# A change to a kernel

A Trainium2 kernel in Tile. Each change is traced through the code before it is run; then its result is given, and at the end why.

## The inputs

The reference program's inputs, by name, type and shape:

~~~text
x: float32 [4, 96, 64, 64]
L0_conv_ln_g: float32 [2, 96]
L0_conv_ln_b: float32 [2, 96]
L0_conv_in_w: float32 [2, 96, 384]
L0_conv_conv_w: float32 [2, 192, 4]
L0_conv_conv_b: float32 [2, 192]
L0_conv_xproj_w: float32 [2, 192, 38]
L0_conv_dt_w: float32 [2, 6, 192]
L0_conv_dt_b: float32 [2, 192]
L0_conv_A_log: float32 [2, 192, 16]
L0_conv_Dp: float32 [2, 192]
L0_conv_out_w: float32 [2, 192, 96]
L0_conv_gp_w: float32 [96, 96]
L0_conv_gp_b: float32 [96]
L0_conv_fus_w: float32 [96, 192]
L0_conv_fus_b: float32 [96]
L0_conv_bn_g: float32 [96]
L0_conv_bn_b: float32 [96]
L1_conv_in_w_a: float32 [192, 96]
L1_conv_conv_w_a: float32 [96, 1, 3, 3]
L1_conv_conv_b_a: float32 [96]
L1_conv_xproj_w_a: float32 [4, 22, 96]
L1_conv_dt_w_a: float32 [4, 96, 6]
L1_conv_dt_b_a: float32 [4, 96]
L1_conv_A_logs_a: float32 [384, 8]
L1_conv_Ds_a: float32 [384]
L1_conv_ln_g_a: float32 [96]
L1_conv_ln_b_a: float32 [96]
L1_conv_out_w_a: float32 [96, 96]
L1_conv_in_w_b: float32 [192, 96]
L1_conv_conv_w_b: float32 [96, 1, 3, 3]
L1_conv_conv_b_b: float32 [96]
L1_conv_xproj_w_b: float32 [4, 22, 96]
L1_conv_dt_w_b: float32 [4, 96, 6]
L1_conv_dt_b_b: float32 [4, 96]
L1_conv_A_logs_b: float32 [384, 8]
L1_conv_Ds_b: float32 [384]
L1_conv_ln_g_b: float32 [96]
L1_conv_ln_b_b: float32 [96]
L1_conv_out_w_b: float32 [96, 96]
L2_attn_w1: float32 [192, 96]
L2_attn_bn1_gamma: float32 [192]
L2_attn_bn1_beta: float32 [192]
L2_attn_bn1_mean: float32 [192]
L2_attn_bn1_var: float32 [192]
L2_attn_r: float32 [192, 192]
L2_attn_i: float32 [192, 192]
L2_attn_rb: float32 [192]
L2_attn_ib: float32 [192]
L2_attn_w2: float32 [96, 192]
L2_attn_bn2_gamma: float32 [96]
L2_attn_bn2_beta: float32 [96]
L2_attn_bn2_mean: float32 [96]
L2_attn_bn2_var: float32 [96]
L2_ffn_W1: float32 [384, 96]
L2_ffn_b1: float32 [384]
L2_ffn_W2: float32 [96, 384]
L2_ffn_b2: float32 [96]
L3_attn_Wqkv: float32 [96, 288]
L3_attn_bqkv: float32 [288]
L3_attn_Wff: float32 [96, 96]
L3_attn_bff: float32 [96]
L3_ffn_W1: float32 [384, 96]
L3_ffn_b1: float32 [384]
L3_ffn_W2: float32 [96, 384]
L3_ffn_b2: float32 [96]
~~~

## The kernel

This version passes the check below. Parts that the changes do not touch are left out, as marked.

~~~python
from contextlib import ExitStack, contextmanager
from heapq import heappop, heappush
from itertools import chain, islice
import numpy as np
import concourse.bass as bass
import concourse.tile as tile
from concourse import mybir
from concourse._compat import with_exitstack
F32 = mybir.dt.float32
BF16 = mybir.dt.bfloat16
F16 = mybir.dt.float16
F8 = mybir.dt.float8e5
AF = mybir.ActivationFunctionType
ALU = mybir.AluOpType
PSUM = bass.MemoryType.PSUM
DRAM = bass.MemoryType.DRAM
NB, C, HW, L = 4, 96, 64, 4096
T, W = 1024, 512
NT, NW = L // T, L // W
DIN, NS0, RK = 192, 16, 6
NS1, NDIR = 8, 4
HID = 192
NF = 64
NHEAD, HD = 6, 16
FF = 384
EPS = 1e-5
def in_psum(index):
    return index % 3 != 2
def shape_constants():
# ... lines 30 to 59 left out
    out["c_selq"] = np.tile(sel, (2, 1, 1))
# ... lines 61 to 86 left out
    def cols(a):
        return np.asarray(a).reshape(-1, C).T
    def halves(a):
        return np.asarray(a).reshape(-1, 2, C).transpose(2, 0, 1).reshape(C, -1)
# ... lines 91 to 97 left out
    def both(n, f):
        return np.concatenate([f(w[q + n + x]) for x in s], 1)
# ... lines 100 to 114 left out
    def split(a):
        q = a[..., 128:, :]
        return np.stack([a[..., :128, :], np.concatenate([q, q], -2)], -2)
# ... lines 118 to 131 left out
    xq = np.stack([w[q + "xproj_w" + x] for x in s], 0)
# ... lines 133 to 152 left out
class Work:
    def __init__(self, steps, count, due):
        self.steps, self.count, self.due = steps, count, due
        self.taken, self.since, self.done = 0, None, False
    def step(self):
        if not self.done:
            weight = next(self.steps, self)
            self.done = weight is self
            self.taken += 1 if self.done else weight or 1
    def pace(self, now):
        if self.since is None:
            self.since = now
        while not self.done and self.taken * (self.due - self.since) < self.count * (now - self.since + 1):
            self.step()
    def finish(self):
        while not self.done:
            self.step()
class Region:
    def __init__(self, ap):
        self.name = ap.tensor.name
        if ap.space == DRAM:
            pairs, rows = ap.ap, (0, 0)
            at = ap.offset
        else:
            (width, count), pairs = ap.ap[0], ap.ap[1:]
            rows = (ap.offset // width, ap.offset // width + count - 1)
            at = ap.offset % width
        span = [step * (n - 1) for step, n in pairs]
        self.box = rows + (at + sum(s for s in span if s < 0), at + sum(s for s in span if s > 0))
    def meets(self, o):
        a, b = self.box, o.box
        return a[0] <= b[1] and b[0] <= a[1] and a[2] <= b[3] and b[2] <= a[3]
    def covers(self, o):
        a, b = self.box, o.box
        return a[0] <= b[0] and b[1] <= a[1] and a[2] <= b[2] and b[3] <= a[3]
class Op:
    def __init__(self, index, engine):
        self.index, self.engine = index, engine
        self.calls, self.after, self.then, self.holds = [], set(), [], {}
        self.cost, self.land, self.ready, self.left = 0.0, 0.0, 0.0, 0
        self.table = self.form = None
class Engine:
    def __init__(self, plan, name):
        self._plan, self._name = plan, name
    def __getattr__(self, method):
        return lambda *a, **kw: self._plan.add(self._name, method, a, kw)
class Pool:
    def __init__(self, plan, pool, bufs, free):
        self.plan, self.pool, self.bufs, self.free, self.rings = plan, pool, bufs, free, {}
    def tile(self, shape, dtype, tag=None, name=None, bufs=None):
        tag = tag or name
        ring = self.rings.setdefault(tag, [0, []])
        n = ring[0] % (bufs or self.bufs)
        ring[0] += 1
        if n == len(ring[1]):
            ring[1].append(self.pool.tile(list(self.free.get(tag, shape)), dtype, name="%s_%d" % (tag, n)))
        t = ring[1][n]
        if tag in self.free:
            self.plan.open_tile(t, ring[1])
        if list(t.shape) != list(shape):
            n = 1
            for k in shape[1:]:
                n *= k
            t = t[0:shape[0], 0:n]
            if len(shape) == 3:
                t = t.rearrange("p (a b) -> p a b", b=shape[2])
        return t
class Hold:
    def __init__(self, ring):
        self.ring, self.ops, self.left, self.buffer = ring, [], 0, None
class Plan:
    TABLE = {AF.Exp: "exp", AF.Silu: "silu", AF.Softplus: "softplus"}
    SWITCH, TURN, SYNC = 1283.0, 100.0, 100.0
    def __init__(self, nc, least=180.0):
        self.nc, self.ops, self.seen, self.open, self.least = nc, [], {}, None, least
        self.holds = {}
        self.tensor, self.vector, self.scalar = (Engine(self, n) for n in ("tensor", "vector", "scalar"))
        self.gpsimd, self.sync = Engine(self, "gpsimd"), Engine(self, "sync")
    def pool(self, pool, bufs, free={}):
        return Pool(self, pool, bufs, free)
    def open_tile(self, t, ring):
        self.holds[t.tensor.name] = Hold(ring)
    @contextmanager
    def side_by_side(self, overlap=25.0):
        self.open, self.overlap = Op(len(self.ops), "tensor"), overlap
        yield
        op, self.open = self.open, None
        self.ops.append(op)
    def add(self, engine, method, a, kw):
        op = self.open or Op(len(self.ops), engine)
        assert op.engine == engine, (op.engine, engine)
# ... lines 244 to 271 left out
    def touch(self, op, region, write):
        writes, reads = self.seen.setdefault(region.name, ([], []))
        for old, by in writes + reads if write else writes:
            if by is not op and region.meets(old):
                op.after.add(by)
        if write:
            for old in (writes, reads):
                old[:] = [(r, by) for r, by in old if not region.covers(r) or by is op]
        (writes if write else reads).append((region, op))
    @staticmethod
    def columns(ap):
        n = 1
        for _, k in ap.ap[1:]:
            n *= k
        return n
# ... lines 287 to 310 left out
    def order(self):
# ... lines 312 to 331 left out
        while len(out) < len(self.ops):
            at, name = min(
                (clock[n] if can[n] else max(clock[n], wait[n][0][0]), n) for n in names if can[n] or wait[n]
            )
            while wait[name] and wait[name][0][0] <= at:
# ... lines 337 to 381 left out
    def run(self, tc):
        def placed(v, holds):
            hold = holds.get(v.tensor.name) if isinstance(v, bass.AP) else None
            return bass.AP(hold.buffer.tensor, v.offset, v.ap) if hold else v
        with tc.manual_schedule():
            for op in self.order():
                for method, a, kw in op.calls:
                    a = [placed(v, op.holds) for v in a]
                    kw = {n: placed(v, op.holds) for n, v in kw.items()}
                    getattr(getattr(self.nc, op.engine), method)(*a, **kw)
class Common:
    def __init__(self, ctx, tc, w):
        nc = self.nc = tc.nc
        self.tc = tc
        self.w = w
        cp = self.cp = ctx.enter_context(tc.tile_pool(name="common", bufs=1))
        nc.scalar.preload_act_table_set("exp_and_others")
        self.v96 = self.load(cp, "w_v96")
        self.mean_w = self.load(cp, "c_mean")
        self.center_w = self.load(cp, "c_center")
        self.ident = self.load(cp, "c_ident")
        self.mhalf = cp.tile([128, T // 128], F32, name="mhalf")
        nc.vector.memset(self.mhalf, -0.5)
    def load(self, pool, name):
        src = self.w[name]
        t = pool.tile(list(src.shape), F32, name=name)
        self.nc.sync.dma_start(out=t, in_=src)
        return t
    def vec(self, name, i=0):
        at, n = V96[name]
        return self.v96[:, at + i:at + i + 1]
    def vecs(self, name):
        at, n = V96[name]
        return self.v96[:, at:at + n]
    def rsqrt(self, pool, src, eps, name):
        nc = self.nc
        p, n = src.shape
        ve = pool.tile([p, n], F32, tag=name + "_e", name=name + "_e")
        nc.vector.tensor_scalar(ve, src, eps, None, ALU.add)
        rs = pool.tile([p, n], F32, tag=name, name=name)
        nc.gpsimd.tensor_tensor(rs, ve, self.mhalf[:p, 0:n], ALU.pow)
        return rs
    def layer_norm_steps(self, wk, ps, x, out, tag="mm", bufs=1):
# ... lines 425 to 427 left out
        sq = wk.tile([C, width], F32, tag="ln_sq", name="ln_sq", bufs=bufs)
        n = width // 128
        for at in range(0, width, W):
            cs = slice(at, at + W)
            mps = ps.tile([C, W], F32, tag=tag, name="ln_cent")
# ... lines 433 to 436 left out
        vps = ps.tile([128, n], F32, tag=tag, name="ln_var")
# ... lines 438 to 441 left out
        rs = self.rsqrt(wk, vps, EPS, "ln_rs")
        yield
        for at in range(0, width, W):
            cs = slice(at, at + W)
            rps = ps.tile([C, W], F32, tag=tag, name="ln_rstd")
# ... lines 447 to 453 left out
def split_steps(nc, x, parts, ps):
    p, n = x.shape
    for part in parts[0:2]:
        nc.scalar.copy(part, x)
        yield
        off = ps.tile([p, n], F32, tag="mm", name="off_ps")
        nc.scalar.copy(off, part)
        nc.vector.tensor_tensor(x, x, off, ALU.subtract)
        yield
    nc.scalar.copy(parts[2], x)
    yield
class Turn:
    rev = False
    def in_psum(self, index):
        return in_psum(index)
    def begin(self, q, yps):
        return False
class Unit:
    def __init__(self, turn, q, r, j, index, rows):
        self.turn, self.q, self.r, self.j, self.index, self.rows = turn, q, r, j, index, rows
        self.spread = turn.in_psum(index)
        self.first = index == 0
        self.round = []
        self.last = False
class Scan:
    LOOK = 5
    def __init__(self, k, rep, ps, n_state, red, bufs):
        self.k = k
        self.rep, self.ps, self.red, self.bufs = rep, ps, red, bufs
        self.ns, self.dl = n_state, 128 // n_state
        self.per = 32 // self.dl
        self.yps = None
    @property
    def nc(self):
        return self.k.nc
    def spread_states(self, src):
        return bass.AP(src.tensor, src.offset, [(T, self.ns), (0, self.dl), (1, T)])
    def spread_channels(self, src, j):
        at = src.offset + j * self.dl * T
        if self.ns == NS0:
            return bass.AP(src.tensor, at, [(0, self.ns), (T, self.dl), (1, T)])
        return bass.AP(src.tensor, at, [(T, self.dl), (0, self.ns), (1, T)])
    def units(self, turn, parts):
        out = []
        for q, groups in enumerate(parts):
            for r in range(self.per):
                new = []
                for g, rows in groups:
                    new.append(Unit(turn, q, r, g * self.per + r, len(out) + len(new), rows))
                    new[-1].round = new
                out += new
            out[-1].last = True
        return out
    def load(self, u):
        nc = self.nc
        u.d = self.rep.tile([128, T], F32, tag="sc_d", name="sc_d", bufs=self.bufs[0])
        nc.sync.dma_start(out=u.d, in_=self.spread_channels(u.turn.dd, u.j))
        if not u.spread:
            u.u = self.rep.tile([128, T], F32, tag="sc_u", name="sc_u", bufs=self.bufs[1])
            nc.sync.dma_start(out=u.u, in_=self.spread_channels(u.turn.ud, u.j))
    def decay(self, u):
        if not u.spread:
            u.s = self.ps.tile([128, T], F32, tag="s", name="s_ps", bufs=2)
            self.nc.scalar.activation(u.s, u.d, AF.Exp, scale=u.turn.acol(u.j))
        else:
            self.nc.scalar.activation(u.d, u.d, AF.Exp, scale=u.turn.acol(u.j))
    def inputs(self, u):
        u.s = self.ps.tile([128, T], F32, tag="s", name="s_ps", bufs=2)
        with self.nc.side_by_side(overlap=25.0 if self.halves(u) else 0.0):
            for h, (table, du) in enumerate(u.turn.spread(u)):
                self.nc.tensor.matmul(u.s[:, h * W:(h + 1) * W], table, du, start=True, stop=True)
    def halves(self, u):
        return u.turn.spread(u)[0][1].ap[0][1] <= 64
# ... lines 527 to 540 left out
    def outputs(self, u):
        u.c = self.rep.tile([128, T], F32, tag="sc_h", name="sc_h", bufs=self.bufs[2])
        self.nc.gpsimd.tensor_tensor(u.c, u.h, u.turn.bc[:, 1, :], ALU.mult)
    def reduce(self, us):
# ... lines 545 to 547 left out
        if r == 0:
            self.yps = self.ps.tile([128, T], F32, tag="y", name="y_ps", bufs=1)
# ... lines 550 to 564 left out
            def at(n):
                return units[n] if 0 <= n < len(units) else None
# ... lines 567 to 601 left out
def stage_mamba(ctx: ExitStack, k: Common, x: bass.AP, mid: bass.AP, bn: bass.AP):
    nc, tc = k.nc, k.tc
    wp = ctx.enter_context(tc.tile_pool(name="m_w", bufs=1))
    pl = Plan(nc)
    wk = pl.pool(ctx.enter_context(tc.tile_pool(name="m_wk", bufs=1)), 2)
    rep = pl.pool(ctx.enter_context(tc.tile_pool(name="m_rep", bufs=1)), 4)
    dr = pl.pool(ctx.enter_context(tc.tile_pool(name="m_dr", bufs=1, space=DRAM)), 3)
    ps = pl.pool(ctx.enter_context(tc.tile_pool(name="m_ps", bufs=1, space=PSUM)), 2, {"mm": [128, W]})
    NCH, CP = DIN // 8, 128
# ... lines 611 to 621 left out
    def vec(name, i, q):
        at = (("conv_b", "dt_b", "Dp").index(name) * 2 + i) * 2 + q
        return v128[:, at:at + 1]
    conv_w = wp.tile([C + 1, 2, 4, DIN], F32, name="conv_w0")
    z_w = wp.tile([C + 1, 2, DIN], F32, name="z_w0")
    dp_p = wp.tile([CP, 2, CP], F32, name="dp_p")
    dp_q = wp.tile([CP, 2, 64], F32, name="dp_q")
    with tc.tile_pool(name="m_ld", bufs=1) as ld:
        in_w = k.load(ld, "w_in0")
        taps = ld.tile([C + 1, 2, 4, DIN], F32, name="w_conv0")
        for g in (slice(0, C), slice(C, C + 1)):
            nc.sync.dma_start(out=taps[g], in_=k.w["w_conv0"][g])
        gl = ld.tile([C, C + 1], F32, name="gl")
        for i in range(2):
# ... lines 636 to 641 left out
            pw = ps.tile([C + 1, 2 * DIN], F32, tag="mm", name="in_ps")
# ... lines 643 to 646 left out
    stats = wp.tile([C, NB * L // W, 6], F32, name="bn_stats")
    hns = []
    for i in range(2):
        hn = wp.tile([C + 1, T + 3], F32, name="hn%d" % i)
# ... lines 651 to 654 left out
    def load_part(b, t):
        s = wk.tile([C, T], F32, tag="seq", name="seq", bufs=4)
        nc.sync.dma_start(out=s, in_=x[b, :, t * T:(t + 1) * T])
        if t == 0:
            images[b] = [[], wk.tile([C, L // W, 6], F32, tag="gp_st", name="gp_st"), None]
# ... lines 660 to 666 left out
        mv = wk.tile([C, 2], F32, tag="gp_mv", name="gp_mv")
        nc.vector.bn_aggr(mv, st.rearrange("p a b -> p (a b)"))
        yield
        gps = ps.tile([C, 1], F32, tag="mm", name="gp_ps")
        nc.tensor.matmul(gps, gp_w, mv[:, 0:1], start=True, stop=True)
        gp = wk.tile([C, 1], F32, tag="gp", name="gp")
        nc.scalar.activation(gp, gps, AF.Relu, bias=k.vec("gp_b"))
        yield
        gps2 = ps.tile([C, 1], F32, tag="mm", name="gp_ps2")
        nc.tensor.matmul(gps2, fus_w[:, 1, :], gp, start=True, stop=True)
        gterm = wk.tile([C, 1], F32, tag="gterm", name="gterm")
        nc.vector.tensor_tensor(gterm, gps2, k.vec("fus_b"), ALU.add)
        images[b][2] = gterm
    class Tokens(Turn):
        def __init__(self, n, b, i, t):
            self.n, self.b, self.i, self.t = n, b, i, t
            self.ready = Work(self.prepare(), 18, 0)
            self.over = Work(self.after(), 4, 0)
            self.carry = None
        def acol(self, j):
            return acol[:, self.i, j:j + 1]
        def carries(self, j):
            if self.carry is None:
                self.carry = wk.tile([128, NCH], F32, tag="carry", name="carry")
            return (
                0.0 if self.t == 0 else turns[self.n - 1].carry[:, j:j + 1],
                None if self.t == NT - 1 else self.carry[:, j:j + 1],
            )
        def spread(self, u):
            at = sum(in_psum(n) for n in range(16 if u.q else 0, u.index))
            if u.q == 0:
                return [(selp[:, at, :], self.du[:, h, :]) for h in range(2)]
            halves = (slice(0, 64), slice(64, 128))
            return [(selq[g, at, :], self.du[g, 2, :]) for g in halves]
        def project(self, n, weights, source, store):
            for h in range(2):
                pz = ps.tile([CP, W], F32, tag="mm", name="in_ps")
# ... lines 704 to 709 left out
            pz = ps.tile([CP, W], F32, tag="mm", name="in_ps")
# ... lines 711 to 719 left out
        def contract(self, p, wp_, wq, src, store):
            for h in range(2):
                out = ps.tile([p, W], F32, tag="mm", name="out_ps")
                g = slice(64 * h, 64 * h + 64)
                nc.tensor.matmul(out, wp_, src[:, h, :], start=True, stop=False)
                nc.tensor.matmul(out, wq[g, :], src[g, 2, :], start=False, stop=True)
                store(slice(h * W, (h + 1) * W), out)
        def to_dram(self, src, tag):
            out = dr.tile([DIN, T], F32, tag=tag, name=tag)
            nc.sync.dma_start(out=out[0:CP, :].rearrange("c (h w) -> c h w", w=W), in_=src[:, 0:2, :])
            for h in range(2):
                nc.sync.dma_start(out=out[CP:DIN, h * W:(h + 1) * W], in_=src[64 * h:64 * h + 64, 2, :])
            return out
        def prepare(self):
# ... lines 734 to 743 left out
            xc = self.xc = wk.tile([CP, 3, W], F32, tag="xc", name="xc")
            def biased(out, name):
                return lambda m, pz: nc.scalar.activation(
                    out[:, m, :], pz, AF.Identity, bias=vec(name, i, int(m == 2))
                )
# ... lines 749 to 753 left out
            dbl = wk.tile([CP, T], F32, tag="dbl", name="dbl", bufs=1)
# ... lines 755 to 757 left out
            bcd = dr.tile([2 * NS0, T], F32, tag="bcd", name="bcd")
            nc.sync.dma_start(out=bcd, in_=dbl[0:2 * NS0, :])
            yield
            delta = wk.tile([CP, 3, W], F32, tag="delta", name="delta", bufs=1)
# ... lines 762 to 768 left out
            du = self.du = wk.tile([CP, 3, W], F32, tag="du", name="du")
# ... lines 770 to 773 left out
            self.bc = wk.tile([128, 2, T], F32, tag="bc", name="bc")
# ... lines 775 to 780 left out
            sz = self.sz = wk.tile([CP, 3, W], F32, tag="sz", name="sz")
# ... lines 782 to 786 left out
        def begin(self, q, yps):
            for h in range(2):
                if q == 0:
                    out, g, m, table = yps[:, h * W:(h + 1) * W], slice(0, CP), h, dp_p
                else:
                    g = slice(64 * h, 64 * h + 64)
                    out, m, table = yps[g, 0:W], 2, dp_q
                nc.tensor.matmul(
                    out, table[g, self.i, :], self.xc[g, m, :], start=True, stop=False, skip_group_check=True
                )
            return True
        def end(self, q, yps):
            if q == 0:
                sz, y = self.sz[:, 0:2, :], yps.rearrange("p (h w) -> p h w", w=W)
            else:
                sz, y = self.sz[:, 2, :], yps[:, 0:W]
            nc.vector.tensor_tensor(sz, y, sz, ALU.mult)
        def after(self):
# ... lines 805 to 813 left out
            for at in range(0, T, W):
                cs = slice(at, at + W)
                pf = ps.tile([C, W], F32, tag="mm", name="fus_ps")
                nc.tensor.matmul(pf, fus_w[:, 0, :], s[:, cs], start=True, stop=True)
                o = wk.tile([C, W], F32, tag="fused", name="fused")
# ... lines 819 to 833 left out
    def plan(s):
        out = []
        n, at = divmod(s, size)
        if at == size - 3 and 2 <= n + 2 < len(turns):
            turns[n + 2].ready.due = (n + 2) * size - sc.LOOK
            out.append(turns[n + 2].ready)
        if at == 6 and 1 <= n <= len(turns):
            turns[n - 1].over.due = s + 9
            out.append(turns[n - 1].over)
        return out
# ... lines 844 to 847 left out
    mv = wp.tile([C, 2], F32, name="bn_mv")
    nc.vector.bn_aggr(mv, stats.rearrange("p a b -> p (a b)"))
    rs = k.rsqrt(wp, mv[:, 1:2], EPS, "bn_rs")
    nc.vector.tensor_tensor(bn[:, 0:1], rs, k.vec("bn_g"), ALU.mult)
    sm = wp.tile([C, 1], F32, name="bn_sm")
# ... lines 853 to 857 left out
def stage_ss2d(ctx: ExitStack, k: Common, x: bass.AP, mid: bass.AP, bn: bass.AP, mid2: bass.AP):
    nc, tc = k.nc, k.tc
    wp = ctx.enter_context(tc.tile_pool(name="s_w", bufs=1))
    big = ctx.enter_context(tc.tile_pool(name="s_big", bufs=1))
    pl = Plan(nc)
    big = pl.pool(big, 2)
    wk = pl.pool(ctx.enter_context(tc.tile_pool(name="s_wk", bufs=1)), 2)
    rep = pl.pool(ctx.enter_context(tc.tile_pool(name="s_rep", bufs=1)), 4)
    dr = pl.pool(ctx.enter_context(tc.tile_pool(name="s_dr", bufs=1, space=DRAM)), 3)
    ps = pl.pool(ctx.enter_context(tc.tile_pool(name="s_ps", bufs=1, space=PSUM)), 2, {"mm": [128, W]})
    NCH = C // 16
    PW = HW + 2
# ... lines 870 to 878 left out
    selbc = wp.tile([3 * NS1, 128], BF16, name="selbc")
    sel_in = wk.tile([C, W], F32, tag="szt", name="szt", bufs=1)[0:3 * NS1, 0:128]
    nc.sync.dma_start(out=sel_in, in_=k.w["c_selbc"])
    nc.vector.tensor_copy(selbc, sel_in)
    CD = C + 2 * NS1
    wdt = wp.tile([C, 2, NDIR, CD], F32, name="wdt1")
    nc.sync.dma_start(out=wdt[:, :, :, C:CD], in_=k.w["w_bcs1"])
    dt_b = wp.tile([CD, 2 * NDIR], F32, name="dt_b1")
    nc.vector.memset(dt_b, 0.0)
    nc.vector.tensor_copy(dt_b[0:C, :], k.vecs("s_dt_b"))
    dsum = wp.tile([C, 2], F32, name="dsum")
    tables = []
    for tag, name in (("du", "w_xdt1"), ("xt", "w_dt1")):
        tab = wk.tile([C, T], F32, tag=tag, name=tag, bufs=1)[0:RK, 0:2 * NDIR * C]
# ... lines 893 to 895 left out
    for i in range(2):
        for tap in range(9):
            nc.vector.tensor_tensor(conv_w[:, i, tap, :], conv_w[:, i, tap, :], in_w[:, i, 0:C], ALU.mult)
        for d in range(NDIR):
            pw = ps.tile([C, C], F32, tag="mm", name="wdt_ps")
# ... lines 901 to 905 left out
    xp = wp.tile([C, PW, PW], F32, name="xp")
    nc.gpsimd.memset(xp, 0.0)
    x0d = dr.tile([NB, C, L], F32, name="x0d", bufs=1)
    nc = k.nc = pl
    def rows(r, n):
        return xp[:, 1 + r:1 + r + n, 1:1 + HW]
    class Block:
        def __init__(self, b, i):
            self.b, self.i, self.rows = b, i, 0
            self.ready = None
        def first_input(self):
            b = self.b
            x0 = self.xc = big.tile([C, L], F32, tag="xc", name="xc")
            xr = self.ysum = big.tile([C, L], F32, tag="ysum", name="ysum")
            st = wk.tile([C, L // W, 6], F32, tag="gn_st", name="gn_st", bufs=1)
# ... lines 921 to 932 left out
            mv = wk.tile([C, 2], F32, tag="gn_mv", name="gn_mv")
            nc.vector.bn_aggr(mv, st.rearrange("p a b -> p (a b)"))
            gm_ps = ps.tile([C, 1], F32, tag="mm", name="gm_ps")
            nc.tensor.matmul(gm_ps, group, mv[:, 0:1], start=True, stop=True)
            gm = wk.tile([C, 1], F32, tag="gm", name="gm")
            nc.vector.tensor_copy(gm, gm_ps)
            dm = wk.tile([C, 1], F32, tag="dm", name="dm")
            nc.vector.tensor_tensor(dm, mv[:, 0:1], gm, ALU.subtract)
            gq = wk.tile([C, 1], F32, tag="gq", name="gq")
            nc.vector.scalar_tensor_tensor(gq, dm, dm, mv[:, 1:2], ALU.mult, ALU.add)
            yield
            gv_ps = ps.tile([C, 1], F32, tag="mm", name="gv_ps")
# ... lines 945 to 947 left out
            shift = wk.tile([C, 1], F32, tag="gn_sh", name="gn_sh")
# ... lines 949 to 955 left out
        def prepare(self):
            i = self.i
            if i == 0:
                yield from self.first_input()
            else:
                self.xc = big.tile([C, L], F32, tag="xc", name="xc")
                self.ysum = big.tile([C, L], F32, tag="ysum", name="ysum")
            first = self is blocks[0]
            yield from self.convolve(0, HW // 4 if first else HW)
            yield from self.gates()
            if first:
                yield from self.convolve(HW // 4, HW)
        def convolve(self, r0, r1):
            i, xc = self.i, self.xc
            run = HW // 4 if self is blocks[0] else HW // 2
            for r in range(r0, r1, 8):
                pa = ps.tile([C, W], F32, tag="mm", name="xc_ps")
# ... lines 973 to 983 left out
        def gates(self):
            i, ysum = self.i, self.ysum
            self.szd = dr.tile([C, L], F32, tag="szd", name="szd")
            for r in range(0, HW, 8):
                pz = ps.tile([C, W], F32, tag="mm", name="z_ps")
                nc.tensor.matmul(pz, in_w[:, i, C:2 * C], rows(r, 8), start=True, stop=True)
                nc.scalar.copy(ysum[:, r * HW:(r + 8) * HW], pz)
                yield
                if r % 32 == 24:
                    cs = slice((r - 24) * HW, (r + 8) * HW)
                    nc.scalar.activation(ysum[:, cs], ysum[:, cs], AF.Silu)
                    nc.sync.dma_start(out=self.szd[:, cs], in_=ysum[:, cs])
        def finish(self):
            b, i = self.b, self.i
            for t in range(L // W):
                cs = slice(t * W, (t + 1) * W)
                ys = self.ysum[:, cs]
                sz = wk.tile([C, W], F32, tag="szt", name="szt", bufs=1)
# ... lines 1002 to 1006 left out
                if i == 1:
                    x0 = wk.tile([C, W], F32, tag="x0", name="x0")
                    nc.sync.dma_start(out=x0, in_=x0d[b, :, cs])
                yield
                po = ps.tile([C, W], F32, tag="mm", name="out_ps")
# ... lines 1012 to 1017 left out
    class Tokens(Turn):
        def __init__(self, block, n, d, t, step):
            self.block, self.n, self.d, self.t, self.step = block, n, d, t, step
            self.rev = d >= 2
            self.ready = Work(self.prepare(), 2, 0)
            self.mixed = Work(self.mix(), 4, 0)
            self.narrowed = Work(self.narrow(), 6, 0)
            self.carry = None
        def acol(self, j):
            return acol[:, self.block.i, self.d, j:j + 1]
        def spread(self, u):
            return [(sel[:, u.j, :], self.du[:, h * W:(h + 1) * W]) for h in range(2)]
        def carries(self, j):
            if self.carry is None:
                self.carry = wk.tile([128, NCH], F32, tag="carry", name="carry")
            return (
                0.0 if self.step == 0 else turns[self.n - 1].carry[:, j:j + 1],
                None if self.step == NT - 1 else self.carry[:, j:j + 1],
            )
        def tokens(self):
            at = self.t * T
            if self.d % 2 == 0:
                return self.block.xc[:, at:at + T]
            xt = wk.tile([C, T], F32, tag="xt", name="xt", bufs=1)
            view = self.block.xc.rearrange("p (h w) -> p w h", w=HW)[:, at // HW:(at + T) // HW, :]
            nc.scalar.copy(xt.rearrange("p (w h) -> p w h", h=HW), view)
            return xt
        def prepare(self):
# ... lines 1046 to 1050 left out
            delta = wk.tile([CD, T], F32, tag="delta", name="delta", bufs=1)
            for at in range(0, T, W):
                pd = ps.tile([CD, W], F32, tag="mm", name="dt_ps")
# ... lines 1054 to 1057 left out
            dd = dr.tile([CD, T], F32, tag="dd", name="dd", bufs=2 + 2)
            nc.sync.dma_start(out=dd, in_=delta)
            yield
            du = wk.tile([C, T], F32, tag="du", name="du", bufs=2)
            nc.gpsimd.tensor_tensor(du, delta[0:C, :], xt, ALU.mult)
            ud = dr.tile([C, T], F32, tag="ud", name="ud", bufs=2 + 1)
            nc.sync.dma_start(out=ud[64:C, :], in_=du[64:C, :])
            self.dd, self.du, self.ud = dd, du, ud
        def narrow(self):
            x = wk.tile([64, 128], F32, tag="bc_in", name="bc_in", bufs=1)
# ... lines 1068 to 1071 left out
            parts = [wk.tile([64, 128], BF16, tag="bc_part%d" % n, name="bc_part", bufs=1) for n in range(3)]
            yield from split_steps(nc, x, parts, ps)
            sd = dr.tile([3, NS1, T], BF16, tag="bcd", name="bcd", bufs=3)
            for n, p in enumerate(parts):
                nc.sync.dma_start(out=bass.AP(sd.tensor, sd[n].offset, part), in_=p)
            self.stack = wk.tile([3 * NS1, T], BF16, tag="bc_stack", name="bc_stack", bufs=2)
            nc.sync.dma_start(out=self.stack, in_=sd.rearrange("n r t -> (n r) t"))
        def mix(self):
            self.bc = wk.tile([128, 2, T], F32, tag="bc", name="bc")
            src = self.dd[C:C + NS1, :]
            nc.sync.dma_start(
                out=self.bc[:, 0, :], in_=bass.AP(src.tensor, src.offset, [(0, 16), (T, NS1), (1, T)])
            )
            yield
            for at in range(0, T, W):
                pb = ps.tile([128, W], F32, tag="mm", name="bc_ps")
                nc.tensor.matmul(pb, selbc, self.stack[:, at:at + W], start=True, stop=True)
                nc.scalar.copy(self.bc[:, 1, at:at + W], pb)
                yield
        def end(self, q, yps):
# ... lines 1092 to 1098 left out
            elif self.d % 2 == 0:
                nc.vector.tensor_tensor(ysum[:, cs], ysum[:, cs], yps, ALU.add)
            else:
                n_w = T // HW
                view = ysum.rearrange("p (h w) -> p w h", w=HW)[:, n_w * t:n_w * (t + 1), :]
                nc.vector.tensor_tensor(view, view, yps.rearrange("p (w h) -> p w h", h=HW), ALU.add)
    blocks = [Block(b, i) for pair in ((0, 1), (2, 3)) for i in range(2) for b in pair]
    turns = []
# ... lines 1107 to 1114 left out
    for n in range(len(blocks)):
        steps, count = [], 0
        if n > 0:
            steps.append(blocks[n - 1].finish())
            count += 33
        if n + 1 < len(blocks):
            steps.append(blocks[n + 1].prepare())
            count += 9 + 8 * 4 + 22 * (1 - blocks[n + 1].i)
        between.append(Work(chain(*steps), count, (n + 1) * slot - 2 - 6 * 2))
        if n + 1 < len(blocks):
            blocks[n + 1].ready = between[-1]
# ... lines 1126 to 1153 left out
def stage_tokens(ctx: ExitStack, k: Common, mid2: bass.AP, out: bass.AP):
    tc = k.tc
    pl = Plan(k.nc, least=180.0)
    wp = ctx.enter_context(tc.tile_pool(name="t_w", bufs=1))
    big = pl.pool(ctx.enter_context(tc.tile_pool(name="t_big", bufs=1)), 1)
    wk = pl.pool(ctx.enter_context(tc.tile_pool(name="t_wk", bufs=1)), 2)
    dr = pl.pool(ctx.enter_context(tc.tile_pool(name="t_dr", bufs=1, space=DRAM)), 4)
    ps = pl.pool(
        ctx.enter_context(tc.tile_pool(name="t_ps", bufs=1, space=PSUM)), 7, {"mm": [128, W]}
    )
    nc = k.nc = pl
    def load_image(b):
        t = big.tile([C, L], F32, tag="t", name="t", bufs=2)
        for r in range(4):
            nc.sync.dma_start(out=t[:, r * 1024:(r + 1) * 1024], in_=mid2[b, :, r * 1024:(r + 1) * 1024])
        return t
    xls = []
    for n in range(2):
        xl = wp.tile([C + 1, L], F32, name="xl%d" % n)
        nc.gpsimd.memset(xl[C:C + 1, :], 1.0)
        xls.append(xl)
    def norm(x, out, load=False, near=False):
        if load or not near:
            rows = wk.tile([C, W], F32, tag="ln_rows", name="ln_rows", bufs=3)
        if load:
            nc.sync.dma_start(out=rows, in_=x)
            x = rows
        cent = ps.tile([C, W], F32, tag="mm", name="ln_cent")
        nc.tensor.matmul(cent, k.center_w, x, start=True, stop=True)
        sq = wk.tile([C, W], F32, tag="ln_sq", name="ln_sq", bufs=2)
        nc.scalar.activation(sq, cent, AF.Square)
        if near:
            var = ps.tile([128, 4], F32, tag="mm", name="ln_var")
            with nc.side_by_side(overlap=240.0):
                for q in range(4):
                    nc.tensor.matmul(
                        var[:, q:q + 1], sq[:, q * 128:(q + 1) * 128], k.mean_w, start=True, stop=True
                    )
            rs = k.rsqrt(wk, var, EPS, "ln_rs")
            nc.scalar.copy(sq, cent)
            cent, rows = sq, ps.tile([C, W], F32, tag="mm", name="ln_rstd")
            with nc.side_by_side(overlap=300.0):
                for q in range(4):
                    nc.tensor.matmul(
                        rows[:, q * 128:(q + 1) * 128], rs[:, q:q + 1].to_broadcast([128, C]), k.ident,
                        start=True, stop=True,
                    )
        else:
            var = ps.tile([1, W], F32, tag="mm", name="ln_var")
            nc.tensor.matmul(var, k.mean_w, sq, start=True, stop=True)
            row = sq[0:1, :]
            nc.vector.tensor_scalar(row, var, EPS, None, ALU.add)
            ve = wk.tile([128, 4], F32, tag="ln_rs_e", name="ln_rs_e")
            nc.sync.dma_start(out=ve, in_=row.rearrange("o (t q) -> o t q", q=4))
            rs = wk.tile([128, 4], F32, tag="ln_rs", name="ln_rs")
            nc.gpsimd.tensor_tensor(rs, ve, k.mhalf[:, 0:4], ALU.pow)
            rd = dr.tile([1, W], F32, tag="ln_rd", name="ln_rd")
            nc.sync.dma_start(out=rd.rearrange("o (t q) -> (o t) q", q=4), in_=rs)
            nc.sync.dma_start(out=rows, in_=bass.AP(rd.tensor, rd.offset, [(0, C), (1, W)]))
        if out.dtype == F8:
            nc.vector.tensor_tensor(out, cent, rows, ALU.mult, saturate=False)
        else:
            nc.vector.tensor_tensor(out, cent, rows, ALU.mult)
    def norms(b, xl):
        for r in range(NW):
            cs = slice(r * W, (r + 1) * W)
            norm(mid2[b, :, cs], xl[0:C, cs], load=True, near=b == 0)
            yield 2
    for _ in norms(0, xls[0]):
        pass
    given = big.tile([128, NF, C], F32, tag="fa", name="fa", bufs=2).rearrange("p k c -> p (k c)")
# ... lines 1225 to 1238 left out
    NH = NF // 2 + 1
    twid = wp.tile([128, NH, 128], F32, name="c_twid")
    late = wp.tile([128, NF - NH, 64], F32, name="c_twid_late")
    for k0 in range(0, NH, 11):
        nc.sync.dma_start(out=twid[:, k0:k0 + 11, :], in_=k.w["c_twid"][:, k0:k0 + 11, :])
    nc.sync.dma_start(out=late, in_=k.w["c_twid"][:, NH:NF, 0:64])
    s1 = k.rsqrt(wp, k.vecs("v1"), EPS, "bn1_rs")
    nc.vector.tensor_tensor(s1, s1, k.vecs("g1"), ALU.mult)
    sm = wp.tile([C, 2], F32, name="bn1_sm")
    nc.vector.tensor_tensor(sm, k.vecs("m1"), s1, ALU.mult)
    nc.vector.tensor_tensor(w1n[:, :, C], k.vecs("be1"), sm, ALU.subtract)
    w1t = wp.tile([C + 1, HID], F32, name="w1t")
    for q in range(2):
        nc.vector.tensor_scalar(w1n[:, q, 0:C], w1n[:, q, 0:C], s1[:, q:q + 1], None, ALU.mult)
        pt = ps.tile([C + 1, C], F32, tag="mm", name="w1_ps")
        nc.tensor.matmul(pt, w1n[:, q, :], k.ident[:C, :C], start=True, stop=True)
        nc.vector.tensor_copy(w1t[:, q * C:(q + 1) * C], pt)
    s2 = k.rsqrt(wp, k.vec("v2"), EPS, "bn2_rs")
    nc.vector.tensor_tensor(s2, s2, k.vec("g2"), ALU.mult)
    b2 = wp.tile([C, 1], F32, name="bn2_b")
    nc.vector.tensor_tensor(b2, k.vec("m2"), s2, ALU.mult)
    nc.vector.tensor_tensor(b2, k.vec("be2"), b2, ALU.subtract)
    nid = wp.tile([C, 2], F32, name="nid")
    nc.vector.tensor_scalar(nid, k.vecs("id"), -1.0, None, ALU.mult)
    nrd = wp.tile([C, 2], F32, name="nrd")
    nc.vector.tensor_scalar(nrd, k.vecs("rd"), -1.0, None, ALU.mult)
    f1 = wp.tile([C, 2, FF], F8, name="f1")
    f2 = wp.tile([128, 2, 3, C], F8, name="f2")
    fb1 = wp.tile([128, 2, 3], F32, name="fb1")
    fb2 = wp.tile([C, 2], F32, name="fb2")
    for i in range(2):
        nc.scalar.activation(f1[:, i, :], f1_in[:, i, :], AF.Copy, saturate=False)
        nc.scalar.activation(f2[:, i, :, :], f2_in[:, i, :, :], AF.Copy, saturate=False)
    fb1q = wp.tile([128, 2, 3], F8, name="fb1q")
    nc.vector.tensor_copy(fb1q, fb1_in, saturate=False)
    nc.vector.tensor_copy(fb1, fb1q)
    fb2q = wp.tile([C, 2], F8, name="fb2q")
    for i, n in enumerate(("fb2a", "fb2b")):
        nc.vector.tensor_copy(fb2q[:, i:i + 1], k.vec(n), saturate=False)
    nc.vector.tensor_copy(fb2, fb2q)
    def spectral(t, xl, ahead):
        xv = xl.rearrange("p (a n) -> p n a", n=NF)
        h = big.tile([128, C, NF], F32, tag="hz", name="h")
        for g in range(NF // 4):
            ph = ps.tile([128, 4, C], F32, tag="mm", name="h_ps")
            with nc.side_by_side(overlap=176.0):
                for j in range(4):
                    for q in range(2):
# ... lines 1287 to 1292 left out
        fa = [big.tile([128, NF, C], F32, tag="fa", name="fa", bufs=2)[:, 0:NH, :] for q in range(2)]
        for g in range(C // 12):
            pf = [ps.tile([128, 12, NH], F32, tag="mm", name="fa_ps") for q in range(2)]
# ... lines 1296 to 1307 left out
        zw = big.tile([128, C, NF], F32, tag="hz", name="zw")
        nc.gpsimd.memset(zw[:, :, NH:NF], 0.0)
        for k0 in range(0, NH, 4):
# ... lines 1311 to 1313 left out
            for q in range(2):
                px = ps.tile([C, nj, 128], F32, tag="mm", name="x_ps")
                with nc.side_by_side(overlap=240.0):
                    for j in range(nj):
                        nc.tensor.matmul(px[:, j, :], fa[q][:, k0 + j, :], twid[:, k0 + j, :], start=True, stop=True)
                u = wk.tile([C, W], F32, tag="u", name="u").rearrange("p (j r) -> p j r", j=4)[:, 0:nj, :]
                re, im = px[:, :, 0:64], px[:, :, 64:128]
                nc.scalar.activation(
                    u[:, :, 0:64], im, AF.Identity, scale=nid[:, q:q + 1], bias=k.vec("rb", q)
                )
                nc.scalar.activation(
                    u[:, :, 64:128], re, AF.Identity, scale=k.vec("id", q), bias=k.vec("ib", q)
                )
                z = wk.tile([C, 4, 128], F32, tag="z%d" % q, name="z")[:, 0:nj, :]
                nc.vector.scalar_tensor_tensor(z, px, k.vec("rd", q), u, ALU.mult, ALU.add)
                if nj == 4:
                    m = wk.tile([C, 4, 128], F32, tag="zm", name="zm")[:, lo:nj, :]
                    mr, mi = m[:, :, 0:64], m[:, :, 64:128]
                    nc.scalar.activation(
                        mr, im[:, lo:nj, :], AF.Identity, scale=k.vec("id", q), bias=k.vec("rb", q)
                    )
                    nc.vector.scalar_tensor_tensor(
                        mr, re[:, lo:nj, :], k.vec("rd", q), mr, ALU.mult, ALU.add
                    )
                    nc.vector.scalar_tensor_tensor(
                        mi, im[:, lo:nj, :], nrd[:, q:q + 1], u[:, lo:nj, 64:128], ALU.mult, ALU.add
                    )
                nc.vector.tensor_scalar(z, z, 0.0, None, ALU.max)
                if nj == 4:
                    nc.vector.tensor_scalar(m, m, 0.0, None, ALU.max)
                    zr, zi = z[:, lo:nj, 0:64], z[:, lo:nj, 64:128]
                    nc.gpsimd.tensor_tensor(zr, zr, mr, ALU.add)
                    nc.gpsimd.tensor_tensor(zi, zi, mi, ALU.subtract)
                zs.append(z)
            yield 2
            pw = ps.tile([128, nj, C], F32, tag="mm", name="zw_ps")
            with nc.side_by_side(overlap=220.0):
                for j in range(nj):
                    for q in range(2):
                        nc.tensor.matmul(pw[:, j, :], zs[q][:, j, :], w2[:, q, :], start=q == 0, stop=q == 1)
            nc.scalar.copy(zw.rearrange("p c n -> p n c")[:, k0:k0 + nj, :], pw)
            yield 1
            if k0 % 8:
                yield from islice(ahead, 1)
        bz = big.tile([128, NF, C], F32, tag="fa", name="bz", bufs=2)
        for g in range(C // 8):
            po = ps.tile([128, 8, NF], F32, tag="mm", name="bz_ps")
            with nc.side_by_side(overlap=65.0):
                for j in range(8):
                    for ri in range(2):
# ... lines 1364 to 1368 left out
            if g % 2:
                nc.scalar.copy(at, po)
            else:
                nc.vector.tensor_copy(at, po)
# ... lines 1373 to 1376 left out
        for g in range(NF // 8):
            po = ps.tile([C, 8, NF], F32, tag="mm", name="o_ps")
            with nc.side_by_side(overlap=220.0):
                for j in range(8):
                    n = g * 8 + j
                    table = twid[:, n, 0:64] if n < NH else late[:, n - NH, :]
                    nc.tensor.matmul(po[:, j, :], bz[:, n, :], table, start=True, stop=True)
            o = wk.tile([C, W], F32, tag="u", name="o").rearrange("p (j n) -> p j n", j=8)
            nc.scalar.activation(o, po, AF.Identity, scale=s2, bias=b2)
            view = tv[:, g * 8:(g + 1) * 8, :]
            nc.vector.tensor_tensor(view, view, o, ALU.add)
            yield 2
    def ffn(t, i, dst, near):
        for r in range(NW):
            cs = slice(r * W, (r + 1) * W)
            xq = wk.tile([C, W], F8, tag="xq", name="xq")
            norm(t[:, cs], xq, near=near)
            yield 2
            hq = wk.tile([128, 3, W], F8, tag="hq", name="hq")
            for j in range(3):
                pf = ps.tile([128, W], F32, tag="mm", name="f1_ps")
                nc.tensor.matmul(pf, f1[:, i, j * 128:(j + 1) * 128], xq, start=True, stop=True)
                y = wk.tile([128, W], F16, tag="fy", name="fy")
                nc.scalar.copy(y, pf)
                nc.vector.tensor_scalar(y, y, fb1[:, i, j:j + 1], 0.0, ALU.add, ALU.max)
                nc.gpsimd.tensor_copy(hq[:, j, :], y, saturate=False)
            yield 1
            po = ps.tile([C, W], F32, tag="mm", name="f2_ps")
            with nc.side_by_side(overlap=0.0):
                for j in range(3):
                    nc.tensor.matmul(po, f2[:, i, j, :], hq[:, j, :], start=j == 0, stop=j == 2)
            o = wk.tile([C, W], F16, tag="fy", name="fo")
            nc.scalar.copy(o, po)
            nc.vector.tensor_scalar(o, o, fb2[:, i:i + 1], None, ALU.add)
            nc.gpsimd.tensor_tensor(t[:, cs], t[:, cs], o, ALU.add)
            if dst is not None:
                nc.sync.dma_start(out=dst[:, cs], in_=t[:, cs])
            yield 1
    def attention(t, xl, near):
        psv = ps.tile([C, C], F32, tag="vk", name="vk_ps", bufs=1)
        for r in range(NW):
            cs = slice(r * W, (r + 1) * W)
            norm(t[:, cs], xl[0:C, cs], near=near)
            yield 2
            for g in range(2):
                pk = ps.tile([128, 2, 2 * C], F32, tag="mm", name="kv_ps")
                with nc.side_by_side(overlap=0.0):
                    for j in range(2):
                        at = r * W + (g * 2 + j) * 128
                        nc.tensor.matmul(pk[:, j, :], xl[:, at:at + 128], w_kv, start=True, stop=True)
                kv = wk.tile([128, 2, 2 * C], F32, tag="kv", name="kv")
                if g:
                    nc.scalar.copy(kv, pk)
                else:
                    nc.vector.tensor_copy(kv, pk)
                with nc.side_by_side(overlap=0.0):
                    for j in range(2):
                        n = (r * 2 + g) * 2 + j
                        nc.tensor.matmul(
                            psv, kv[:, j, C:2 * C], kv[:, j, 0:C], start=n == 0, stop=n == L // 128 - 1
                        )
            yield 1
        vk = wk.tile([C, C], F32, tag="vk", name="vk", bufs=1)
        nc.vector.tensor_tensor(vk, psv, heads, ALU.mult)
        pm = ps.tile([C, C], F32, tag="mm", name="m_ps")
        nc.tensor.matmul(pm, vk, w_ff, start=True, stop=True)
        m = wk.tile([C, C], F32, tag="m", name="m", bufs=1)
        nc.vector.tensor_copy(m, pm)
        pq = ps.tile([C + 1, C], F32, tag="mm", name="qm_ps")
        nc.tensor.matmul(pq, w_q, m, start=True, stop=True)
        qm = wk.tile([C + 1, C], F32, tag="qm", name="qm", bufs=1)
        nc.vector.tensor_copy(qm, pq)
        yield 1
        for r in range(NW):
            cs = slice(r * W, (r + 1) * W)
            po = ps.tile([C, W], F32, tag="mm", name="at_ps")
            nc.tensor.matmul(po, qm, xl[:, cs], start=True, stop=True)
            nc.vector.scalar_tensor_tensor(t[:, cs], po, k.vec("bff"), t[:, cs], ALU.add, ALU.add)
            yield 1
    ts = []
    spectral_steps = NF // 4 + C // 12 + 3 * 9 + C // 8 + 2 * NF // 8
    rest_steps = 2 * 4 * NW + 3 * NW + 1 + NW
    for b in range(NB + 1):
        streams = []
        if b < NB:
            ts.append(load_image(b))
            ahead, count = iter(()), spectral_steps
            if b + 1 < NB:
                ahead, count = norms(b + 1, xls[0]), spectral_steps + 2 * NW
            streams.append((spectral(ts[b], xls[0], ahead), count))
        if b > 0:
            t = ts[b - 1]
            near = b == NB
            steps = chain(ffn(t, 0, None, near), attention(t, xls[1], near), ffn(t, 1, out[b - 1], near))
            streams.append((steps, rest_steps))
        done = [0] * len(streams)
        live = list(range(len(streams)))
        while live:
            n = min(live, key=lambda n: done[n] / streams[n][1])
            weight = next(streams[n][0], 0)
            done[n] += weight
            if not weight:
                live.remove(n)
    pl.run(tc)
    k.nc = pl.nc
@with_exitstack
def kernel_body(ctx: ExitStack, tc: tile.TileContext, x: bass.AP, w: dict, out: bass.AP):
    k = Common(ctx, tc, w)
    dp = ctx.enter_context(tc.tile_pool(name="mids", bufs=1, space=DRAM))
    mid = dp.tile([NB, C, L], F32, name="mid")
    mid2 = dp.tile([NB, C, L], F32, name="mid2")
    bn = k.cp.tile([C, 2], F32, name="bn_scale")
    stage_mamba(k, x, mid, bn)
    stage_ss2d(k, x, mid, bn, mid2)
    stage_tokens(k, mid2, out)
def kernel(**inputs):
    import concourse.bacc as _bacc
    from concourse.bass_utils import run_bass_kernel_spmd as _run
    nc = _bacc.Bacc("TRN2", target_bir_lowering=False, num_devices=1)
    given = {n: np.asarray(a) for n, a in inputs.items()}
    arrays = {"x": np.ascontiguousarray(given.pop("x")).reshape(NB, C, L)}
    arrays.update(arrange(given))
    arrays.update(shape_constants())
    arrays = {f"in_{n}_dram": a for n, a in arrays.items()}
    aps = {
        n[3:-5]: nc.dram_tensor(n, a.shape, mybir.dt.from_np(a.dtype), kind="ExternalInput").ap()
        for n, a in arrays.items()
    }
    out = nc.dram_tensor("out_0_dram", (NB, C, L), F32, kind="ExternalOutput").ap()
    with tile.TileContext(nc) as tc:
        kernel_body(tc, aps.pop("x"), aps, out)
    r = _run(nc, [arrays], core_ids=[0])
    return r.results[0]["out_0_dram"].reshape(NB, C, HW, HW)
~~~

## The check

Each version is built for the chip and then run in the instruction-level simulator with its race detector on. The run must end, and the outputs must be finite and agree with the reference within bounds. A version can fail by a data race, a semaphore race, a deadlock, NaN or inf, wrong values, a read of memory that it has not written, or a refusal by the build. The simulator fills memory that was never written with NaN and refuses most reads of bytes that still belong to an earlier tile. Tile gives a tile its slot at its first write; tiles of one tag take their slots in the order in which the code first writes them, while other ready work may be reordered; a deadlock over slots is found when the kernel is built.

## Change 1, to the kernel above

~~~diff
--- before.py
+++ after.py
@@ -1172,52 +1172,31 @@
         xl = wp.tile([C + 1, L], F32, name="xl%d" % n)
         nc.gpsimd.memset(xl[C:C + 1, :], 1.0)
         xls.append(xl)
-    def norm(x, out, load=False, near=False):
-        if load or not near:
-            rows = wk.tile([C, W], F32, tag="ln_rows", name="ln_rows", bufs=3)
+    mean = wp.tile([C, C], F32, name="mean")
+    nc.vector.memset(mean, 1.0 / C)
+    eps = wp.tile([C, 1], F32, name="eps")
+    nc.vector.memset(eps, EPS)
+    def norm(x, out, load=False):
         if load:
+            rows = wk.tile([C, W], F32, tag="ln_rows", name="ln_rows")
             nc.sync.dma_start(out=rows, in_=x)
             x = rows
         cent = ps.tile([C, W], F32, tag="mm", name="ln_cent")
         nc.tensor.matmul(cent, k.center_w, x, start=True, stop=True)
-        sq = wk.tile([C, W], F32, tag="ln_sq", name="ln_sq", bufs=2)
+        sq = wk.tile([C, W], F32, tag="ln_sq", name="ln_sq")
         nc.scalar.activation(sq, cent, AF.Square)
-        if near:
-            var = ps.tile([128, 4], F32, tag="mm", name="ln_var")
-            with nc.side_by_side(overlap=240.0):
-                for q in range(4):
-                    nc.tensor.matmul(
-                        var[:, q:q + 1], sq[:, q * 128:(q + 1) * 128], k.mean_w, start=True, stop=True
-                    )
-            rs = k.rsqrt(wk, var, EPS, "ln_rs")
-            nc.scalar.copy(sq, cent)
-            cent, rows = sq, ps.tile([C, W], F32, tag="mm", name="ln_rstd")
-            with nc.side_by_side(overlap=300.0):
-                for q in range(4):
-                    nc.tensor.matmul(
-                        rows[:, q * 128:(q + 1) * 128], rs[:, q:q + 1].to_broadcast([128, C]), k.ident,
-                        start=True, stop=True,
-                    )
+        var = ps.tile([C, W], F32, tag="mm", name="ln_var")
+        nc.tensor.matmul(var, mean, sq, start=True, stop=True)
+        nc.scalar.activation(sq, var, AF.Ln, bias=eps)
+        nc.scalar.activation(sq, sq, AF.Exp, scale=-0.5)
+        if out.dtype == F8:
+            nc.vector.tensor_tensor(out, cent, sq, ALU.mult, saturate=False)
         else:
-            var = ps.tile([1, W], F32, tag="mm", name="ln_var")
-            nc.tensor.matmul(var, k.mean_w, sq, start=True, stop=True)
-            row = sq[0:1, :]
-            nc.vector.tensor_scalar(row, var, EPS, None, ALU.add)
-            ve = wk.tile([128, 4], F32, tag="ln_rs_e", name="ln_rs_e")
-            nc.sync.dma_start(out=ve, in_=row.rearrange("o (t q) -> o t q", q=4))
-            rs = wk.tile([128, 4], F32, tag="ln_rs", name="ln_rs")
-            nc.gpsimd.tensor_tensor(rs, ve, k.mhalf[:, 0:4], ALU.pow)
-            rd = dr.tile([1, W], F32, tag="ln_rd", name="ln_rd")
-            nc.sync.dma_start(out=rd.rearrange("o (t q) -> (o t) q", q=4), in_=rs)
-            nc.sync.dma_start(out=rows, in_=bass.AP(rd.tensor, rd.offset, [(0, C), (1, W)]))
-        if out.dtype == F8:
-            nc.vector.tensor_tensor(out, cent, rows, ALU.mult, saturate=False)
-        else:
-            nc.vector.tensor_tensor(out, cent, rows, ALU.mult)
+            nc.vector.tensor_tensor(out, cent, sq, ALU.mult)
     def norms(b, xl):
         for r in range(NW):
             cs = slice(r * W, (r + 1) * W)
-            norm(mid2[b, :, cs], xl[0:C, cs], load=True, near=b == 0)
+            norm(mid2[b, :, cs], xl[0:C, cs], load=True)
             yield 2
     for _ in norms(0, xls[0]):
         pass
@@ -1386,11 +1365,11 @@
             view = tv[:, g * 8:(g + 1) * 8, :]
             nc.vector.tensor_tensor(view, view, o, ALU.add)
             yield 2
-    def ffn(t, i, dst, near):
+    def ffn(t, i, dst):
         for r in range(NW):
             cs = slice(r * W, (r + 1) * W)
             xq = wk.tile([C, W], F8, tag="xq", name="xq")
-            norm(t[:, cs], xq, near=near)
+            norm(t[:, cs], xq)
             yield 2
             hq = wk.tile([128, 3, W], F8, tag="hq", name="hq")
             for j in range(3):
@@ -1412,11 +1391,11 @@
             if dst is not None:
                 nc.sync.dma_start(out=dst[:, cs], in_=t[:, cs])
             yield 1
-    def attention(t, xl, near):
+    def attention(t, xl):
         psv = ps.tile([C, C], F32, tag="vk", name="vk_ps", bufs=1)
         for r in range(NW):
             cs = slice(r * W, (r + 1) * W)
-            norm(t[:, cs], xl[0:C, cs], near=near)
+            norm(t[:, cs], xl[0:C, cs])
             yield 2
             for g in range(2):
                 pk = ps.tile([128, 2, 2 * C], F32, tag="mm", name="kv_ps")
@@ -1466,8 +1445,7 @@
             streams.append((spectral(ts[b], xls[0], ahead), count))
         if b > 0:
             t = ts[b - 1]
-            near = b == NB
-            steps = chain(ffn(t, 0, None, near), attention(t, xls[1], near), ffn(t, 1, out[b - 1], near))
+            steps = chain(ffn(t, 0, None), attention(t, xls[1]), ffn(t, 1, out[b - 1]))
             streams.append((steps, rest_steps))
         done = [0] * len(streams)
         live = list(range(len(streams)))
~~~

### Trace

1. Hunks in order.
 a. Hunk 1 adds `mean` [96,96] and `eps` [96,1] in `wp`, each filled by a Vector memset.
 b. `norm` loses `near`. `rows` is allocated only for `load`, with the pool's 2 buffers in place of 3. `ln_sq` keeps 2 through the pool default.
 c. The `near` arm goes: `rsqrt`, the copy of `cent`, and the `ln_rstd` PSUM tile. So does the far arm: the DMA to `ve`, the GpSimd `pow`, and the `ln_rd` DRAM round trip.
 d. A [96,512] `ln_var` in tag `mm`, a matmul with `mean`, an `AF.Ln` with `bias=eps`, and an in-place `AF.Exp` with `scale=-0.5` replace them. The last multiply reads `cent` and `sq`.
 e. Hunks 2 to 4 drop `near` from `ffn`, `attention`, and their calls.

2. Names. Is a `near` still passed or read? `norm(x, out, load=False)` is called as `norm(mid2[b, :, cs], xl[0:C, cs], load=True)`, `norm(t[:, cs], xq)` and `norm(t[:, cs], xl[0:C, cs])`. The chain reads `ffn(t, 0, None), attention(t, xls[1]), ffn(t, 1, out[b - 1])`, and the two definitions match. `rows` is read only under `if load`. No stale name in the printed lines.

3. Arithmetic. `mean` is 1/96 in every cell. A matmul gives `lhsT.T @ rhs`, so `var[m, n]` is the sum over 96 partitions k of `sq[k, n]`/96, the same for each of the 96 rows m. `sq` holds the square of the centred value, so this is the variance, already spread over the channels. The old far arm took one row and spread it by a DMA with step 0 over C; the new matmul yields that layout directly. Then `exp(-0.5 * ln(var + 1e-5))` equals `(var + 1e-5) ** -0.5`, which is the old `pow` with `mhalf` = -0.5. Same value, same columns.

4. Domain. Can `Ln` see zero or less? `var` is a sum of squares times 1/96, so at least 0, and the affine step adds `eps` before the lookup. The least argument is 1e-5, whose log is about -11.5, and the exponential's argument is then at most 5.76, giving 316. No inf or NaN arises from this chain.

5. First write of the new constants. `nc = k.nc = pl` stands before the memsets, so they go into the plan as operations. `touch` records a write under the tensor name, and later reads that meet that region take `op.after.add(by)`. The matmul reads all 96x96 elements of `mean` and the memset writes all of them; the `Ln` reads all of `eps` [96,1]. The parsing of arguments inside `add` is left out, but its job includes keyword APs such as `bias=b2` and `bias=k.vec("rb", q)`, each an AP operand of an activation; whole tiles as positional outputs occur too, in `nc.vector.tensor_scalar(nid, ...)`. `bias=eps` and `memset(mean, ...)` have these forms. The new names do not meet the printed names `c_mean`, `mid` or `m_0`.

6. Legality. The matmul has K=96, M=96, N=512, and an fp32 output of 2048 bytes: one bank, as the Trainium skill's PSUM page requires. Both operands are SBUF fp32 from partition 0. `Ln` reads PSUM and writes SBUF on ScalarE; its bias is a per-partition SBUF operand of 96 rows matching the output. `Exp` works in SBUF with an immediate scale. The last multiply has one PSUM input, `cent`, and one SBUF input, `sq`; the limit of one PSUM tensor for VectorE holds. The F8 arm keeps `saturate=False`.

7. Reuse of `sq` by hand. Call 0 takes `ln_sq_0`: Square writes it, the matmul reads it, Ln writes it, Exp reads and writes it, and the multiply reads it. Does Ln overwrite before the matmul has read? On a write `touch` walks `writes + reads`, so Ln follows the matmul; it also reads the matmul's output. Exp follows Ln, and the multiply follows Exp. Call 1 uses `ln_sq_1`; call 2 returns to `ln_sq_0`, and its Square follows call 0's multiply by the recorded read. A middle call, say 101, takes slot 1 after call 99. The interleaving of two streams changes nothing, since the regions decide. Consecutive ScalarE operations over the same bytes are not assumed safe by queue order alone: the code is emitted under Tile, which inserts the semaphores.

8. `ln_rows` with 2 buffers. The load of trip 2 writes `ln_rows_0`, whose last read is the `center_w` matmul of trip 0. That read is recorded, so the DMA waits for it. In the old far arm `rows` was also a later DMA target, which is why it outlived `x`; that use is gone. Trip 7 uses slot 1 after trip 5. It closes.

9. PSUM slots. Does the change ask for more banks at once? `mm` has 7 buffers and `vk` 1, eight banks in all. A norm holds `cent` to the multiply, and `var` between its matmul and Ln: two at most. The deleted far arm held the same two, and the near arm had `var` beside `cent` and then `rows`. Slots for tag `mm` are `Hold` objects given buffers in `order`, which is partly left out. Could many `cent` tiles fill all seven while each waits for a `var`? Allocation is made in that unseen ordering; the old code made the identical pair of requests, `cent` then `var`, with `cent` held longer, through a DMA and a DRAM trip. The new chain has no extra tile between, so the pressure is not greater. What the allocator does in the worst case is not printed, so a small doubt stays.

10. Bank access. `var` is written by TensorE and read by ScalarE; `cent` is read by ScalarE in Square and VectorE in the multiply. The multiply follows Exp, Ln, matmul and Square by data, so no two engines meet on `cent`'s bank within one norm. Reuse of a buffer by a later tile is ordered by Tile on the real tensor. Each of the two matmuls has `start=True, stop=True` and writes a bank of its own, hence no open group is disturbed.

11. Activation tables. `Plan.TABLE` has Exp, Silu and Softplus but not `Ln`. Does that miss an entry? Square, Identity and Relu are also absent and are used, so the map tolerates absent functions in scheduling. It describes costs of switching (`SWITCH = 1283.0`), not the loads. Would `Ln` run with `exp_and_others` loaded by the preload? The Trainium skill's ScalarE page says a missing function gives wrong values without a fault, and that a pass of the compiler back end puts a load before each activation that needs one. The Silu and Softplus of earlier stages likewise need sets beyond the one preload, and nothing printed loads them by hand. So a switch costs time only, possibly twice per norm.

12. Accuracy. The exp measures up to 165 ULP in [1,2) and is computed at 187 over [-10,10], about 2e-5 relative; the argument here lies in a range like that. The page gives no figure for ln. An absolute log error of 1e-5 becomes 5e-6 relative. The result feeds an fp8 cast in `ffn`, where a value close to a rounding edge may move one step; such flips are rare at 2e-5 against an fp8e5 step of about 25 percent, and are averaged over 96 inputs. The check's bounds are not printed, but a large departure is not expected.

13. Space and leftovers. `mean` adds 384 bytes per partition and `eps` 4 before padding; the third `ln_rows` of 2048 bytes goes, with the small `ln_rs` tiles. SBUF use falls. `k.mean_w` and `k.mhalf` are still loaded or set and used elsewhere. `dr` loses its only printed tile; a pool without tiles leaves no wait behind. The removed DMAs carried their own dependencies, and their only consumers, `rs` and `rows`, went with them.

14. Weighing. No printed line breaks an order, a shape or a value. The riskiest new access is Ln overwriting `sq` while the mean matmul reads it, closed in the plan by `for old, by in writes + reads if write else writes` and in the emitted code by the semaphores that Tile inserts. The remaining doubts are the unseen slot ordering and the ln accuracy. The forecast is that the version passes.

Verdict before the run: it passes the check (chance of passing: 88 in 100).

### Result

The version passed the check.

## Why change 1 passed

A near version produced NaN or inf:

~~~text
NonfiniteError: xq_0_23783 has 1925 nonfinite elements, 3.9164225260416665%
~~~

From that version to this one:

~~~diff
--- before.py
+++ after.py
@@ -1188,5 +1188,6 @@
         var = ps.tile([C, W], F32, tag="mm", name="ln_var")
         nc.tensor.matmul(var, mean, sq, start=True, stop=True)
-        nc.scalar.activation(sq, var, AF.Sqrt, bias=eps)
+        nc.scalar.activation(sq, var, AF.Ln, bias=eps)
+        nc.scalar.activation(sq, sq, AF.Exp, scale=-0.5)
         if out.dtype == F8:
             nc.vector.tensor_tensor(out, cent, sq, ALU.mult, saturate=False)
~~~

The place most easily broken is the exponent of the variance. For an F8 output `norm` ends with `nc.vector.tensor_tensor(out, cent, sq, ALU.mult, saturate=False)`, so `sq` must hold the reciprocal root. `nc.scalar.activation(sq, var, AF.Ln, bias=eps)` followed by `nc.scalar.activation(sq, sq, AF.Exp, scale=-0.5)` gives (var + 1e-5) to the power -0.5, the value the removed `pow` with `mhalf` gave.

The near version wrote `AF.Sqrt` there and kept the multiply. Its output was the centred value times the standard deviation, which is the normalised value times the variance plus 1e-5. The message names `xq`, the F8 tile [96, 512]: 1925 of 49152 elements is the 3.9164 percent it prints. The likely cause is overflow of float8e5 under `saturate=False`; the message does not say whether the elements are inf or NaN, and earlier norms with the same fault may have enlarged `t`. The first bad line lies in the arithmetic, not in an order.

The deciding rule comes from the code: multiplying by `sq` normalises only when `sq` is the inverse root. `eps` keeps the log's argument at least 1e-5. `touch` makes the `Ln` write follow, in the plan, the matmul that reads `sq`, and Tile inserts the semaphores for that order. Behaviour on a chip is not run.

The trace in hindsight. The forecast was right. Step 3 decided it by deriving the power -0.5 before the multiply, and step 4 bounded the factor: 1e-5 to the power -0.5 is about 316. No step that the result rests on is false. Step 9's claim that the old code held `cent` longer is true of the far arm only: the near arm copies `cent` into `sq` before it asks for `rows`. Step 5 leans partly on left-out argument parsing in `add`, step 9 on the left-out slot choice in `order`, and step 13 says `k.mean_w` is "used elsewhere", which only left-out lines could show. The pass settles, for the build and simulator, that no slot deadlock was found and that the log-exp route met the bounds; its accuracy on a chip is not run.

To carry over. When a change replaces a power by activation functions, work out the sign and size of the final exponent together with the multiply that uses it, and check the range before a cast with `saturate=False`.
